# A change to a kernel

A Trainium2 kernel in raw Bass for eight cores. Each change is traced through the code before it is run; then its result is given, and at the end why.

## The inputs

From the reference program:

~~~python
kernel_name = 'mk_decoder_preln_d4_seqx_r8_9e159d'
~~~

The reference program's inputs, by name, type and shape, before any split over the cores:

~~~text
x: float32 [8, 256, 128]
ctx_1024: float32 [8, 64, 128]
mask_1xSxS2_if1: int32 [1, 256, 64]
L0_attn_Wq: float32 [128, 128]
L0_attn_Wk: float32 [128, 128]
L0_attn_Wv: float32 [128, 128]
L0_attn_Wo: float32 [128, 128]
L0_attn_norm_w: float32 [16]
L0_xattn_Wq: float32 [128, 128]
L0_xattn_bq: float32 [128]
L0_xattn_Wk: float32 [128, 128]
L0_xattn_bk: float32 [128]
L0_xattn_Wv: float32 [128, 128]
L0_xattn_bv: float32 [128]
L0_xattn_Wo: float32 [128, 128]
L0_xattn_bo: float32 [128]
L0_ffn_weight: float32 [128, 128]
L0_ffn_bias: float32 [128]
L1_attn_W_kv: float32 [128, 32]
L1_attn_g_kv: float32 [32]
L1_attn_W_kdec: float32 [32, 128]
L1_attn_W_vdec: float32 [32, 128]
L1_attn_W_q: float32 [128, 64]
L1_attn_W_qdec: float32 [64, 128]
L1_attn_W_krope: float32 [128, 512]
L1_attn_W_qrope: float32 [64, 512]
L1_attn_W_o: float32 [128, 128]
L1_ffn_centroids: float32 [16, 128]
L1_ffn_expert_biases: float32 [16]
L1_ffn_Wr: float32 [16, 128, 128]
L1_ffn_br: float32 [16, 128]
L1_ffn_Ws: float32 [2, 128, 128]
L1_ffn_bs: float32 [2, 128]
L2_attn_q_proj_weight: float32 [128, 128]
L2_attn_k_proj_weight: float32 [128, 128]
L2_attn_v_proj_weight: float32 [128, 128]
L2_attn_o_proj_weight: float32 [128, 128]
L2_xattn_Wq: float32 [128, 128]
L2_xattn_bq: float32 [128]
L2_xattn_Wk: float32 [128, 128]
L2_xattn_bk: float32 [128]
L2_xattn_Wv: float32 [128, 128]
L2_xattn_bv: float32 [128]
L2_xattn_Wo: float32 [128, 128]
L2_xattn_bo: float32 [128]
L2_ffn_router_w: float32 [64, 128]
L2_ffn_e_bias: float32 [64]
L2_ffn_gate_w: float32 [64, 128, 64]
L2_ffn_up_w: float32 [64, 128, 64]
L2_ffn_down_w: float32 [64, 64, 128]
L2_ffn_sh_gate_w: float32 [128, 256]
L2_ffn_sh_up_w: float32 [128, 256]
L2_ffn_sh_down_w: float32 [256, 128]
L3_attn_wq: float32 [128, 128]
L3_attn_wk: float32 [128, 128]
L3_attn_wv: float32 [128, 128]
L3_attn_wo: float32 [128, 128]
L3_attn_norm1_w: float32 [128]
L3_attn_norm2_w: float32 [128]
L3_attn_w1: float32 [512, 128]
L3_attn_w2: float32 [128, 512]
L3_attn_w3: float32 [512, 128]
L3_xattn_Wq: float32 [128, 128]
L3_xattn_bq: float32 [128]
L3_xattn_Aq: float32 [16, 128]
L3_xattn_Bq: float32 [128, 16]
L3_xattn_Wf: float32 [256, 128]
L3_xattn_bf: float32 [256]
L3_xattn_Af: float32 [16, 128]
L3_xattn_Bf: float32 [256, 16]
L3_xattn_Wp: float32 [128, 128]
L3_xattn_bp: float32 [128]
L3_xattn_Ap: float32 [16, 128]
L3_xattn_Bp: float32 [128, 16]
L3_ffn_Wr: float32 [8, 128]
L3_ffn_W1: float32 [8, 512, 128]
L3_ffn_b1: float32 [8, 512]
L3_ffn_W2: float32 [8, 128, 512]
L3_ffn_b2: float32 [8, 128]
~~~

## The kernel

This version passes the check below. Parts that the changes do not touch are left out, as marked.

~~~python
from contextlib import ExitStack, contextmanager
import numpy as np
import concourse.bass as bass
from concourse import mybir
F32 = mybir.dt.float32
F32R = mybir.dt.float32r
BF16 = mybir.dt.bfloat16
I32 = mybir.dt.int32
ALU = mybir.AluOpType
ACT = mybir.ActivationFunctionType
X = mybir.AxisListType.X
ds = bass.ds
P = 128
ALL = 8
# ... lines 15 to 17 left out
ALL_TILES = ALL * T
# ... lines 19 to 125 left out
def linear_attention_and_cross(nc, net):
    H, D, G = 8, 16, 2
    J = H // G
    DUO, FIRST = 2, 4
# ... lines 130 to 132 left out
    CROSS, TT, PREPARE = ALL // DUO, DUO * T, ALL
# ... lines 134 to 137 left out
    with layer(nc, net, "l0a") as (sem, sb):
# ... lines 139 to 153 left out
        x_kT, x_vT, key_map = sb("x_kT", [P, ALL * C]), sb("x_vT", [P, ALL * C]), sb("key_map", [P, ALL * C])
        key_bias, masked_bias, row_keep = sb("key_bias", [P, ALL * C]), sb("masked_bias", [P, ALL, T, C]), sb("row_keep", [P, CROSS, TT, C])
        values = sb("values", [C, ALL, P])
# ... lines 157 to 174 left out
        kv_psum, kq_psum, kv_ready, kq_ready = sem("kv_psum"), sem("kq_psum"), sem("kv_ready"), sem("kq_ready")
# ... lines 176 to 180 left out
        V_READS, KQ_READS = 3, 3
# ... lines 182 to 187 left out
        kv_ps, w_ps = ps[:, 7, 0:3 * P], ps[:, 6, 0:3 * P]
        amax_ps = ps[:, 5, 0:P]
        ctx_ps, x_k_ps, x_v_ps, map_ps, bias_ps, values_ps = ps[:, 0, :], ps[:, 1, :], ps[:, 2, :], ps[:, 3, :], ps[:, 0, :], ps[0:C, 1:3, :]
        def x_hT_ps(c):
            return ps[:, 6 + c % 2, :]
        def x_s_ps(c):
            return ps[:, (0, 3)[c % 2], 0:TT * C]
        def x_pT_ps(c):
            return ps[0:C, 1 + c % 2, :]
        def x_y_ps(c):
            return ps[:, 4 + c % 2, :]
        with nc.Block(no_gpsimd_drain=True) as block:
            @block.gpsimd
            def _(pool):
                pool.memset(net.zeros_bf[:], 0.0).then_inc(zeroed, 1)
                pool.memset(v1[:], 0.0).then_inc(cleared, 1)
                pool.memset(state[:], 0.0).then_inc(cleared, 1)
                pool.wait_ge(cleared, 2)
                def counts(b):
                    pool.wait_ge(scaled, 1 if T * (b + 1) <= FIRST else 2)
                    if b > 1:
                        pool.wait_ge(o_psum, b - 1)
                    pool.tensor_copy(v1[:, b % 2, :, :, D:E1], net.rstd[:, b * T:(b + 1) * T].unsqueeze(2).unsqueeze(3).to_broadcast([P, T, H, 1])).then_inc(counted, 1)
                for b in range(2):
                    counts(b)
                for b in range(ALL):
                    duo = b // DUO
                    rows = slice(b % DUO * T * H, (b % DUO + 1) * T * H)
                    pool.wait_ge(raw_ready, b + 1)
                    if duo > 1:
                        pool.wait_ge(rms_step, rms_steps * (duo - 1))
                    pool.tensor_tensor(sq[:, duo % 2, rows], raw[:, duo % 2, rows], raw[:, duo % 2, rows], ALU.mult).then_inc(squared, 1)
                    if b + 2 < ALL:
                        counts(b + 2)
                    if b == 2:
                        make_constants(pool, net, made)
                    if b % DUO == DUO - 1:
                        pool.wait_ge(rms_step, rms_steps * (duo + 1))
                        pool.wait_ge(onT_psum, duo)
                        pool.tensor_tensor(on[:], raw[:, duo % 2, :, 0:D], rms[:].unsqueeze(2).to_broadcast([P, ROWS, D]), ALU.mult).then_inc(on_ready, 1)
                both = [m[:].unsqueeze(1).to_broadcast([P, DUO, T, C]) for m in (keep, penalty)]
                pool.wait_ge(mask_ready, 2)
                pool.wait_ge(map_ready, 2)
                for c in range(CROSS):
                    own = slice(DUO * c, DUO * (c + 1))
                    bias = key_bias[:, DUO * c * C:DUO * (c + 1) * C].rearrange("p (j c) -> p j c", j=DUO).unsqueeze(2).to_broadcast([P, DUO, T, C])
                    pool.tensor_tensor(masked_bias[:, own], bias, both[0], ALU.mult).then_inc(bias_step, 1)
                    pool.wait_ge(bias_step, c + 1)
                    pool.tensor_tensor(masked_bias[:, own], masked_bias[:, own], both[1], ALU.add).then_inc(masked_ready, 1)
                    pool.wait_ge(x_norm_step, norm_steps(EARLY) + (norm_steps(TT) if c == CROSS - 1 else 0))
                    scale = net.rstd[:, c * TT:(c + 1) * TT].rearrange("p (j t) -> p j t", j=DUO).unsqueeze(3).to_broadcast([P, DUO, T, C])
                    pool.tensor_tensor(row_keep[:, c].rearrange("p (j t) c -> p j t c", j=DUO), scale, both[0], ALU.mult).then_inc(keep_ready, 1)
                pool.wait_ge(ctx_ready, 1)
                for j in range(2):
                    pool.tensor_copy(net.ctxT2[:, :, j * C:(j + 1) * C], net.ctxT[:, 0:B * C].rearrange("p (b c) -> p b c", c=C)).then_inc(doubled, 1)
                for c in range(CROSS):
                    pool.wait_ge(x_tail_step, 3 * TT * (c + 1))
                    if c > 1:
                        pool.wait_ge(ends_ready, c - 1)
                    tiles = slice(c * TT, (c + 1) * TT)
                    pool.tensor_tensor(x_centred[:, c % 2], net.x[:, tiles, :], net.mean[:, tiles].unsqueeze(2).to_broadcast([P, TT, P]),
                                       ALU.subtract).then_inc(row_centred, 1)
                pool.wait_ge(doubled, 2)
            @block.tensor
            def _(pe):
                pe.wait_ge(zeroed, 1)
                keep_warm(pe, net, 14)
                pe.wait_ge(net.loaded["L0_attn"], 16)
                pe.wait_ge(centring_ready, 1)
                pe.matmul(w_ps[:, 0:2 * P], centring[:], w["Wkv"], start=True, stop=True)
                pe.matmul(w_ps[:, 2 * P:3 * P], centring[:], w["Wq"], start=True, stop=True).then_inc(w_psum, 1)
                w_k, w_kv, w_v, w_q = W[:, 0:P], W[:, 0:2 * P], W[:, P:2 * P], W[:, 2 * P:3 * P]
                def state_turn(b):
                    if b == 0:
                        pe.wait_ge(amax_ready, 1)
                        pe.transpose(amax_ps, amax[:].to_broadcast([P, P]), ident).then_inc(amax_psum, 1)
                    pe.wait_ge(counted, b + 1)
                    pe.wait_ge(kq_ready, KQ_READS * (b + 1))
                    pe.wait_ge(kv_ready, V_READS * (b + 1))
                    pe.matmul(state_ps.rearrange("p (h e) -> p h e", e=E1), k0[:, b % 2], v1[:, b % 2, 0, :, 0:E1],
# ... lines 268 to 273 stand in the diff
                            for i in range(4):
# ... lines 275 to 280 stand in the diff
                    pe.wait_ge(oT_ready, b + 1)
                    pe.wait_ge(raw_ready, b)
                    if b > DUO:
                        pe.wait_ge(tail_step, tail_steps * ((b - 1) // DUO - 1) + 1)
                    for t in range(T):
                        for g in range(G):
                            last = pe.transpose(oTT_ps[:, (t * G + g) * P:(t * G + g + 1) * P],
                                                oT[:, g * S + t * P:g * S + (t + 1) * P], ident)
                    last.then_inc(oTT_psum, 1)
                def project_turn(b):
                    pe.wait_ge(w_ready, 1)
                    pe.wait_ge(net.loaded[f"xT{b * X_LOADS // ALL}"], 16)
                    pe.wait_ge(kv_ready, V_READS * b)
                    tokens = [slice((b * T + t) * P, (b * T + t + 1) * P) for t in range(T)]
                    both = slice(b * S, (b + 1) * S)
                    pe.matmul(kv_ps[:, 0:2 * P], net.xT[:, tokens[0]], w_kv, start=True, stop=True)
                    pe.matmul(kv_ps[:, 2 * P:3 * P], net.xT[:, tokens[1]], w_v, start=True, stop=True).then_inc(kv_psum, 1)
                    pe.wait_ge(state_ready, b)
                    pe.matmul(kq_ps[:, 0:S], w_k, net.xT[:, both], start=True, stop=True)
                    pe.matmul(kq_ps[:, S:2 * S], w_q, net.xT[:, both], start=True, stop=True).then_inc(kq_psum, 1)
                def output_turn(b):
                    def products(g, t):
                        for j in range(J):
                            last = pe.matmul(o_ps[32 * j:32 * j + 32, g * S + t * P:g * S + (t + 1) * P], v1[:, b % 2, t, g * J + j, :],
                                             sT[:, t, g * J + j, :], start=(t == 0), stop=(t == 0 or g == G - 1))
                        return last
                    pe.wait_ge(oT_ready, b)
                    pe.wait_ge(s_ready, T * b + 1)
                    for g in range(G):
                        products(g, 0)
                    pe.wait_ge(state_ready, b + 1)
                    for g in range(G):
                        pe.matmul(o_ps[:, g * S + P:(g + 1) * S], state[:, g * J:(g + 1) * J, :].rearrange("p j e -> p (j e)"), q[:, b % 2, P:S],
                                  start=(g == 0), stop=False)
                    pe.wait_ge(s_ready, T * b + 2)
                    for g in range(G):
                        last = products(g, 1)
                    last.then_inc(o_psum, 1)
                def columns_turn(b):
                    if b % DUO == DUO - 1:
                        duo = b // DUO
                        pe.wait_ge(on_ready, duo + 1)
                        pe.wait_ge(raw_ready, min(b + 2, ALL))
                        for t in range(DUO * T):
                            last = pe.transpose(onT_ps[:, t * P:(t + 1) * P], on[:, t * H:(t + 1) * H, :].rearrange("p h d -> p (h d)"), ident)
                        last.then_inc(onT_psum, 1)
                def final_turn(b):
                    if b % DUO == DUO - 1:
                        pe.wait_ge(wo_ready, 1)
                        pe.wait_ge(onT_ready, b // DUO + 1)
                        for t in range(DUO * T):
                            last = pe.matmul(y_ps[:, t * P:(t + 1) * P], onT[:, t * P:(t + 1) * P], Wo[:], start=True, stop=True)
                        last.then_inc(y_psum, 1)
                def context_turn(_):
                    pe.wait_ge(net.loaded["ctx"], 16)
                    pe.wait_ge(net.loaded["L0_xattn"], 16)
                    pe.wait_ge(s_ready, T * ALL)
                    for n in range(ALL * C // P):
                        last = pe.transpose(ctx_ps[:, n * P:(n + 1) * P], net.ctx[:, n, :], ident)
                    last.then_inc(ctx_psum, 1)
                    pe.wait_ge(ctx_ready, 1)
                    pe.matmul(x_k_ps, wx["Wk"], net.ctxT[:], start=True, stop=True).then_inc(x_kv_psum, 1)
                    pe.matmul(x_v_ps, wx["Wv"], net.ctxT[:], start=True, stop=True).then_inc(x_kv_psum, 1)
                def map_turn(_):
                    pe.wait_ge(x_k_ready, 1)
                    pe.wait_ge(q_centred, 3)
                    pe.matmul(map_ps, WqT[:], x_kT[:], start=True, stop=True).then_inc(map_psum, 1)
                    pe.matmul(bias_ps, wx["bq"].to_broadcast([P, P]), x_kT[:], start=True, stop=True).then_inc(map_psum, 1)
                def values_turn(_):
                    pe.wait_ge(x_v_ready, 1)
                    for b in range(ALL):
                        last = pe.matmul(values_ps[:, b // 4, (b % 4) * P:(b % 4 + 1) * P], x_vT[:, b * C:(b + 1) * C], wx["Wo"], start=True, stop=True)
                    last.then_inc(values_psum, 1)
                def x_input_turn(c):
                    pe.wait_ge(tail_step, tail_steps * c + 1)
                    if c > 1:
                        pe.wait_ge(x_hT_ready, c - 1)
                    if c == 0:
                        pe.wait_ge(state_ready, ALL)
                    if c == 1:
                        pe.wait_ge(kv_ready, V_READS * ALL)
                    for t in range(TT):
                        last = pe.transpose(x_hT_ps(c)[:, t * P:(t + 1) * P], net.x[:, c * TT + t, :], ident)
                    last.then_inc(x_hT_psum, 1)
                def x_score_turn(c):
                    if c == 0:
                        pe.wait_ge(map_ready, 2)
                    if c > 1:
                        pe.wait_ge(x_s_step, 2 * (c - 2) + 1)
                    keep_warm(pe, net, FILL if c else 0, (0, 3)[c % 2])
                    pe.wait_ge(x_hT_ready, c + 1)
                    for t in range(TT):
                        own = slice((DUO * c + t // T) * C, (DUO * c + t // T + 1) * C)
                        last = pe.matmul(x_s_ps(c)[:, t * C:(t + 1) * C], x_hT[:, c % 2, t * P:(t + 1) * P], key_map[:, own], start=True, stop=True)
                    last.then_inc(x_s_psum, 1)
                def x_probs_turn(c):
                    if c == 0:
                        pe.wait_ge(values_ready, 1)
                    if c > 1:
                        pe.wait_ge(x_pT_ready, c - 1)
                    keep_warm(pe, net, FILL, 1 + c % 2)
                    pe.wait_ge(x_p_ready, TT * (c + 1))
                    for t in range(TT):
                        last = pe.transpose(x_pT_ps(c)[:, t * P:(t + 1) * P], x_p[:, c % 2, t, :], ident)
                    last.then_inc(x_pT_psum, 1)
                def x_output_turn(c):
                    if c == 0:
                        pe.wait_ge(oT_ready, ALL)
                    if c == 1:
                        pe.wait_ge(tail_step, tail_steps * CROSS)
                    if c > 1:
                        pe.wait_ge(x_tail_step, 3 * TT * (c - 2) + TT)
                    keep_warm(pe, net, FILL, 4 + c % 2)
                    pe.wait_ge(x_pT_ready, c + 1)
                    for t in range(TT):
# ... lines 396 to 402 stand in the diff
            @block.scalar
            def _(act):
                def rows_turn(b):
                    duo = b // DUO
                    act.wait_ge(oTT_psum, b + 1)
                    if duo > 1:
                        act.wait_ge(on_ready, duo - 1)
                    act.copy(raw[:, duo % 2, b % DUO * T * H:(b % DUO + 1) * T * H],
                             oTT_ps.rearrange("p (h e) -> p h e", e=32)[:, :, 0:E1]).then_inc(raw_ready, 1)
                def project_turn(b):
                    def values():
                        act.wait_ge(kv_psum, b + 1)
                        act.wait_ge(scaled, 1 if T * (b + 1) <= FIRST else 2)
                        for t in range(T):
                            n = b * T + t
                            act.activation(v1[:, b % 2, t, :, 0:D], kv_ps[:, (t + 1) * P:(t + 2) * P].rearrange("p (h d) -> p h d", h=H), ACT.Copy,
                                           scale=rstd_squared[:, n:n + 1]).then_inc(kv_ready, 1)
                        act.copy(k0[:, b % 2], kv_ps[:, 0:P]).then_inc(kv_ready, 1)
                    if b > 0:
                        values()
                    act.wait_ge(kq_psum, b + 1)
                    for c in range(2):
                        act.activation(kz[:, b % 2, c, :], kq_ps[:, 0:S], ACT.Copy, scale=w["of_side"][:, c:c + 1]).then_inc(kq_ready, 1)
                    act.copy(q[:, b % 2], kq_ps[:, S:2 * S]).then_inc(kq_ready, 1)
                    if b == 0:
                        values()
                def output_turn(b):
                    act.wait_ge(o_psum, b + 1)
                    act.copy(oT[:], o_ps).then_inc(oT_ready, 1)
                def columns_turn(b):
                    if b % DUO == DUO - 1:
                        act.wait_ge(onT_psum, b // DUO + 1)
                        act.copy(onT[:], onT_ps).then_inc(onT_ready, 1)
                act.wait_ge(w_psum, 1)
                act.copy(W[:], w_ps).then_inc(w_ready, 1)
                act.wait_ge(net.loaded["L0_attn"], 16)
                act.activation(Wo[:], w["Wo"], ACT.Copy, scale=w["norm_w"]).then_inc(wo_ready, 1)
                act.wait_ge(cleared, 2)
                def context_turn(_):
                    act.wait_ge(ctx_psum, 1)
                    act.copy(net.ctxT[:], ctx_ps).then_inc(ctx_ready, 1)
                    act.wait_ge(net.loaded["L0_xattn"], 16)
                    act.wait_ge(x_kv_psum, 1)
                    act.activation(x_kT[:], x_k_ps, ACT.Identity, bias=wx["bk"]).then_inc(x_k_ready, 1)
                    act.wait_ge(x_kv_psum, 2)
                    act.activation(x_vT[:], x_v_ps, ACT.Identity, bias=wx["bv"]).then_inc(x_v_ready, 1)
                def map_turn(_):
                    act.wait_ge(map_psum, 1)
                    act.mul(key_map[:], map_ps, x_scale).then_inc(map_ready, 1)
                    act.wait_ge(map_psum, 2)
                    act.mul(key_bias[:], bias_ps, x_scale).then_inc(map_ready, 1)
                def x_input_turn(c):
                    act.wait_ge(x_hT_psum, c + 1)
                    if c > 1:
                        act.wait_ge(x_s_psum, c - 1)
                    act.copy(x_hT[:, c % 2], x_hT_ps(c)).then_inc(x_hT_ready, 1)
                def x_score_turn(c):
                    act.wait_ge(max_ready, c + 1)
                    if c > 1:
                        act.wait_ge(x_pT_psum, c - 1)
                        act.wait_ge(inverted, c - 1)
                    for t in range(TT):
                        act.activation(x_p[:, c % 2, t, :], x_s[:, c % 2, t, :], ACT.Exp, bias=nmax[:, c % 2, t:t + 1],
                                       accum_out=total[:, c % 2, t:t + 1]).then_inc(x_p_ready, 1)
                def x_probs_turn(c):
                    act.wait_ge(x_pT_psum, c + 1)
                    if c > 1:
                        act.wait_ge(x_y_psum, c - 1)
                    act.copy(x_pT[:, c % 2], x_pT_ps(c)).then_inc(x_pT_ready, 1)
                in_turns(act, [(-PREPARE - 3, x_probs_turn, CROSS),
                               (-1, rows_turn, ALL), (-PREPARE, context_turn, 1), (1, project_turn, ALL),
                               (-PREPARE - 1, map_turn, 1), (-PREPARE - 1, x_input_turn, CROSS),
                               (-2, columns_turn, ALL), (0, output_turn, ALL),
                               (-PREPARE - 2, x_score_turn, CROSS)])
            @block.vector
            def _(dve):
                dve.wait_ge(net.loaded["ident"], 16)
                dve.tensor_scalar(centring[:], ident, -1.0 / P, None, ALU.add).then_inc(centring_ready, 1)
                def scales(some, before):
                    norm_scales(dve, net, norm_step, some, before)
                    dve.wait_ge(norm_step, before + norm_steps(some.stop - some.start))
                    dve.tensor_scalar(floor[:, some], net.norm_a[:, some], LN_EPS, None, ALU.mult).then_inc(moments, 1)
                    dve.tensor_tensor(rstd_squared[:, some], net.rstd[:, some], net.rstd[:, some], ALU.mult).then_inc(scaled, 1)
                def statistics(first, last):
                    for n in range(first, last):
                        if n % (ALL_TILES // X_LOADS) == 0:
                            dve.wait_ge(net.loaded[f"x{n * X_LOADS // ALL_TILES}"], 16)
                        dve.bn_stats(net.stats[:, n, :], net.x[:, n, :]).then_inc(moments, 1)
                statistics(0, FIRST)
                dve.wait_ge(moments, FIRST)
                scales(slice(0, FIRST), 0)
                dve.wait_ge(net.loaded["L0_ffn"], 16)
                dve.tensor_reduce(amax[:], w8, X, ALU.max, apply_absolute_value=True).then_inc(amax_ready, 1)
                quantising = Steps(dve, quant_step, 0, SCALE_STEPS + 1 + QUANT_STEPS)
                dve.wait_ge(net.loaded["L0_attn"], 16)
                dve.wait_ge(cleared, 2)
                def scales_turn(b):
                    if b == 0:
                        statistics(FIRST, ALL_TILES)
                        dve.wait_ge(moments, ALL_TILES + 1)
                        scales(slice(FIRST, ALL_TILES), norm_steps(FIRST))
                        dve.wait_ge(moments, ALL_TILES + 2)
                def quantise_turn(b):
                    if b == 0:
                        dve.wait_ge(amax_psum, 1)
                        quantising.done(dve.tensor_reduce(amax_all[:], amax_ps, X, ALU.max))
                    elif b == 3:
                        quantising.settle()
                        fp8_scale(quantising, amax_all[:], w_scale[:], net.w_inverse[:])
                        quantising.done(dve.tensor_scalar(w_scaled[:], w8, w_scale[:], None, ALU.mult))
                        quantising.settle()
                        quantise(quantising, w_scaled[:], w_power[:], net.w_quantised[:])
                        quantising.close()
                def state_turn(b):
                    dve.wait_ge(state_psum, b + 1)
                    dve.wait_ge(o_psum, b)
                    dve.tensor_tensor(state[:, :, 0:E1], state_ps.rearrange("p (h e) -> p h e", e=E1),
                                      w["of_head16"].unsqueeze(2).to_broadcast([P, H, E1]), ALU.mult).then_inc(state_ready, 1)
                def diagonal_turn(b):
                    dve.wait_ge(s_psum, b + 1)
# ... lines 523 to 528 stand in the diff
                    duo = b // DUO
                    own = Steps(dve, rms_step, duo, rms_steps)
                    dve.wait_ge(squared, DUO * (duo + 1))
                    dve.wait_ge(on_ready, duo)
                    own.done(dve.tensor_reduce(var[:], sq[:, duo % 2, :, 0:D], X, ALU.add))
                    lowest = floor[:, duo * DUO * T:(duo + 1) * DUO * T].unsqueeze(2).to_broadcast([P, DUO * T, H])
                    own.done(dve.scalar_tensor_tensor(den[:].rearrange("p (n h) -> p n h", h=H), sq[:, duo % 2, :, D].rearrange("p (n h) -> p n h", h=H),
                                                      LN_EPS, lowest, ALU.mult, ALU.max))
                    own.settle()
                    own.done(dve.scalar_tensor_tensor(var[:], var[:], 1.0 / D, den[:], ALU.mult, ALU.add))
                    own.settle()
                    inverse_root(own, var[:], rms[:], tmp[:])
                    own.close()
                def final_turn(b):
                    if b % DUO == DUO - 1:
                        duo = b // DUO
                        own = Steps(dve, tail_step, duo, tail_steps)
                        dve.wait_ge(y_psum, duo + 1)
                        residual(own, net, duo, y_ps.rearrange("p (t d) -> p t d", d=P), DUO * T)
                        own.close()
                def x_scales(some, before):
                    norm_scales(dve, net, x_norm_step, some, before)
                def early_scales_turn(_):
                    dve.wait_ge(counted, ALL)
                    dve.wait_ge(tail_step, tail_steps * (CROSS - 1))
                    x_scales(slice(0, EARLY), 0)
                def mask_turn(_):
                    dve.wait_ge(net.loaded["mask"], 16)
                    dve.tensor_scalar(keep[:], net.mask[:], 0, None, ALU.not_equal).then_inc(mask_ready, 1)
                    dve.wait_ge(mask_ready, 1)
                    dve.tensor_scalar(penalty[:], keep[:], -1.0, 1.0e9, ALU.add, ALU.mult).then_inc(mask_ready, 1)
                def centre_turn(_):
                    dve.wait_ge(net.loaded["L0_xattn"], 16)
                    dve.bn_stats(q_mean[:, 0:6], wx["WqT"]).then_inc(q_centred, 1)
                    dve.wait_ge(q_centred, 1)
                    dve.bn_aggr(q_mean[:, 6:8], q_mean[:, 0:6]).then_inc(q_centred, 1)
                    dve.wait_ge(q_centred, 2)
                    dve.tensor_scalar(WqT[:], wx["WqT"], q_mean[:, 6:7], None, ALU.subtract).then_inc(q_centred, 1)
                def late_scales_turn(_):
                    dve.wait_ge(tail_step, tail_steps * CROSS)
                    x_scales(slice(EARLY, ALL_TILES), norm_steps(EARLY))
                def values_turn(_):
                    dve.wait_ge(values_psum, 1)
                    dve.tensor_tensor(values[:], values_ps.rearrange("c a (b d) -> c (a b) d", d=P),
                                      wx["bo"][0:C].unsqueeze(1).to_broadcast([C, ALL, P]), ALU.add).then_inc(values_ready, 1)
                def x_score_turn(c):
                    own = Steps(dve, x_s_step, c, 2)
                    by_row = x_s[:, c % 2].rearrange("p t c -> p (t c)")
                    dve.wait_ge(x_s_psum, c + 1)
                    dve.wait_ge(keep_ready, c + 1)
                    if c > 1:
                        dve.wait_ge(x_p_ready, TT * (c - 1))
                    own.done(dve.tensor_tensor(by_row, x_s_ps(c), row_keep[:, c].rearrange("p t c -> p (t c)"), ALU.mult))
                    own.settle()
                    dve.wait_ge(masked_ready, c + 1)
                    own.done(dve.tensor_tensor(by_row, by_row, masked_bias[:, DUO * c:DUO * (c + 1)].rearrange("p b t c -> p (b t c)"), ALU.add))
                    own.settle()
                    own.close()
                    dve.tensor_reduce(nmax[:, c % 2], x_s[:, c % 2], X, ALU.max, negate=True).then_inc(max_ready, 1)
                def x_final_turn(c):
                    dve.wait_ge(x_p_ready, TT * (c + 1))
                    dve.reciprocal(x_rden[:], total[:, c % 2, :]).then_inc(inverted, 1)
                    dve.wait_ge(inverted, c + 1)
                    dve.wait_ge(x_y_psum, c + 1)
                    own = Steps(dve, x_tail_step, c, 3 * TT)
                    for t in range(TT):
                        rows = net.x[:, c * TT + t, :]
                        own.done(dve.scalar_tensor_tensor(rows, x_y_ps(c)[:, t * P:(t + 1) * P], x_rden[:, t:t + 1], rows, ALU.mult, ALU.add))
                    for t in range(TT):
                        dve.wait_ge(x_tail_step, own.turn * own.per_turn + t + 1)
                        own.done(dve.bn_stats(net.stats[:, c * TT + t, :], net.x[:, c * TT + t, :]))
                    for t in range(TT):
                        dve.wait_ge(x_tail_step, own.turn * own.per_turn + TT + t + 1)
                        own.done(dve.bn_aggr(net.moments[:, c * TT + t, :], net.stats[:, c * TT + t, :]))
                    own.close()
                def ffn_scales(some, before):
                    own = Steps(dve, f_norm_step, 1, before)
                    v = net.norm_a[:, some]
                    own.done(dve.tensor_scalar(v, net.var[:, some], 1.0, LN_EPS, ALU.mult, ALU.add))
                    own.settle()
                    inverse_root(own, v, net.rstd[:, some], net.norm_b[:, some])
                def early_ffn_turn(_):
                    dve.wait_ge(x_tail_step, 3 * EARLY)
                    dve.wait_ge(keep_ready, CROSS)
                    ffn_scales(slice(0, EARLY), 0)
                def late_ffn_turn(_):
                    dve.wait_ge(x_tail_step, 3 * ALL_TILES)
                    ffn_scales(slice(EARLY, ALL_TILES), 1 + ROOT_STEPS)
                def x_ends_turn(c):
                    dve.wait_ge(row_centred, c + 1)
# ... lines 619 to 625 stand in the diff
SLOT = P // 2
EXPAND_AT = (1, 2, 4)
def in_turn(eng, steps, turns=B):
    leads = [lead for lead, _ in steps]
    for b in range(-max(0, *leads), turns - min(0, *leads)):
        for lead, step in steps:
            if 0 <= b + lead < turns:
                step(b + lead)
def is_first(b):
    return isinstance(b, int) and b == 0
RANK_Q, RANK_KV, ROPE, RANK_EPS = 64, 32, 32, 1e-6
def head_attention(nc, net, name, rows, pair_rope=False, latent=False):
    NARROW, WIDE = slice(0, P), slice(P, S)
    w = net.weights[name]
    ident, ident_bf = net.ident, net.ident_bf
    of_lane, ones_bf = net.of_lane, net.ones_bf
    scale = (D8 + (ROPE if latent else 0)) ** -0.5
    ps = net.psum
    with layer(nc, net, name) as (sem, sb):
        h, hT = sb("h", [P, T, P]), sb("hT", [P, S])
        qT, kT = sb("qT", [P, S]), sb("kT", [P, S])
        qz, kz = sb("qz", [P, 4, S]), sb("kz", [P, 4, S])
        p = sb("p", [P, 3, H16, P])
        nmax, rest = sb("nmax", [P, 4, H16]), sb("rest", [P, T, H16])
        mz = sb("mz", [P, T, 4 * P], BF16)
        oT = sb("oT", [P, T, 4 * P])
        rden, o = sb("rden", [P, T, H16, 1]), sb("o", [P, T, H16, D8])
        onT = sb("onT", [P, T, P])
        v1, mparts = net.v1, net.mparts
        if pair_rope:
            turned, across = sb("turned", [P, 2, S]), sb("across", [P, 2, S])
            W = sb("W", [P, 5, P])
            scaled = sem("scaled")
            q_w, q_across, k_w, k_across, v_w = (W[:, n, :] for n in range(5))
        elif latent:
            low, low_sq = sb("low", [P, S]), sb("low_sq", [P, T, RANK_KV])
            kv, kvT = sb("kv", [P, T, RANK_KV]), sb("kvT", [RANK_KV, S])
            power, power_root, power_tmp = sb("power", [P, T]), sb("power_root", [P, T]), sb("power_tmp", [P, T])
            Wkv = sb("Wkv", [RANK_KV, 2 * P])
            turned, across = sb("turned", [P, 2, 4, S]), sb("across", [P, 2, 4, S])
            q_rope, k_rope = sb("q_rope", [P, 4, S]), sb("k_rope", [P, 4, S])
            scaled, kv_psum, low_psum, low_ready, squared = sem("scaled"), sem("kv_psum"), sem("low_psum"), sem("low_ready"), sem("squared")
            root_step, kv_ready, kvT_psum, kvT_ready = sem("root_step"), sem("kv_ready"), sem("kvT_psum"), sem("kvT_ready")
            rope_psum, turned_ready, roped = sem("rope_psum"), sem("turned_ready"), sem("roped")
        else:
            q_w, k_w, v_w = w["Wq"], w["Wk"], w["Wv"]
        norm_step, h_ready, hT_psum, hT_ready = sem("norm_step"), sem("h_ready"), sem("hT_psum"), sem("hT_ready")
        k_psum, q_psum, v_psum = sem("k_psum"), sem("q_psum"), sem("v_psum")
        rope_step, q_ready, k_ready, kz_ready, qz_ready, v_ready = (
            sem("rope_step"), sem("q_ready"), sem("k_ready"), sem("kz_ready"), sem("qz_ready"), sem("v_ready"))
        s1_psum, s1_read, m_step, mT_psum, mz_ready = sem("s1_psum"), sem("s1_read"), sem("m_step"), sem("mT_psum"), sem("mz_ready")
        s2_psum, s2_read, o_psum, oT_ready, oTT_psum = sem("s2_psum"), sem("s2_read"), sem("o_psum"), sem("oT_ready"), sem("oTT_psum")
        inverted, on_ready, onT_psum, onT_ready, y_psum = sem("inverted"), sem("on_ready"), sem("onT_psum"), sem("onT_ready"), sem("y_psum")
        kept, tail_step = sem("kept"), sem("tail_step")
        hT_ps, q_ps, k_ps, v_ps = ps[:, 4, 0:S], ps[:, 5, :], ps[:, 6, :], ps[:, 7, 0:T * P]
        if latent:
            hT_ps, q_ps, k_ps, v_ps = ps[:, 6, 0:S], ps[:, 0, :], ps[:, 2, :], ps[:, 3, 0:T * P]
            kv_ps, low_ps, kvT_ps = ps[:, 5, 0:T * RANK_KV], ps[:, 7, 0:S], ps[0:RANK_KV, 1, 0:S]
            rope_ps = tuple(tuple(ps[:, at:at + 2, :].rearrange("p a (g s) -> p (a g) s", s=S) for at in banks) for banks in ((0, 2), (6, 4)))
        mT_ps = ps[:, 7, :].bitcast(BF16)[:, 0:4 * P]
        out_ps = (ps[:, 1, :], ps[:, 0, :])
        rows_ps = (ps[:, 3, :], ps[:, 2, :])
        cols_ps, y_ps = (ps[:, 5, 0:P], ps[:, 4, 0:P]), (ps[:, 7, 0:P], ps[:, 6, 0:P])
        def lane(i):
            return slice(32 * i, 32 * i + 32)
        with nc.Block(no_gpsimd_drain=True) as block:
            @block.gpsimd
            def _(pool):
                if latent:
                    pool.wait_ge(turned_ready, 2)
                    pool.tensor_tensor(k_rope[:], turned[:, 0], across[:, 0], ALU.add).then_inc(roped, 1)
                pool.wait_ge(q_ready, 1)
                pool.tensor_tensor(qz[:], qT[:].unsqueeze(1).to_broadcast([P, 4, S]), of_lane.unsqueeze(2).to_broadcast([P, 4, S]),
                                   ALU.mult).then_inc(qz_ready, 1)
                if pair_rope:
                    for t in range(T):
                        pool.tensor_scalar(net.y[:, t, :], net.x[:, t, :], net.mean[:, t:t + 1], net.rstd[:, t:t + 1],
                                           ALU.subtract, ALU.mult).then_inc(kept, 1)
            @block.tensor
            def _(pe):
# ... lines 706 to 747 left out
                def rows_turn(t):
# ... lines 749 to 832 left out
                rows_turn(1)
                rows_turn(0)
# ... lines 835 to 1755 left out
def quantised_linear(nc, net):
# ... lines 1757 to 1759 left out
    with layer(nc, net, "L0_ffn") as (sem, sb):
# ... lines 1761 to 1775 left out
        with nc.Block(no_gpsimd_drain=True) as block:
# ... lines 1777 to 1802 left out
            def _(dve):
# ... lines 1804 to 1815 left out
                def quantise_turn(b):
# ... lines 1817 to 1832 left out
                in_turn(dve, [(1, quantise_turn), (0, final_turn)], TURNS)
# ... lines 1834 to 1868 left out
def prologue(nc, net, held):
# ... lines 1870 to 1876 left out
    net.ctxT = keep("ctxT", [P, ALL * C], F32)
# ... lines 1878 to 1886 left out
def program(nc, inputs, fields, out, names=tuple(LAYERS)):
    with ExitStack() as held:
# ... lines 1889 to 1903 left out
        net.ctx = held.enter_context(nc.sbuf_tensor("ctx", [P, ALL * C // P, P], F32))
# ... lines 1905 to 2095 left out
~~~

## The check

Each version is built for the chip and then run in the instruction-level simulator with its race detector on. The run must end, and the outputs must be finite and agree with the reference within bounds. A version can fail by a data race, a semaphore race, a deadlock, NaN or inf, wrong values, a read of memory that it has not written, or a refusal by the build. The simulator fills memory that was never written with NaN and refuses most reads of bytes that still belong to an earlier tile. The race detector takes semaphore waits and drains, with what follows from them, as order. Queue order serves between TensorE's matmuls and transposes, except in the row-tile case below; on another engine it does not order a compute instruction's write after an earlier compute instruction's read, whatever the distance. It also counts as data races, when nothing orders them, two engines on one PSUM bank and 32-partition quadrant, reads included; two matmuls from different row tiles of one tiling mode into one bank and quadrant; and two Pool instructions in which different Q7 cores both read or both write the same 16 partitions, the cores being counted from each operand's start partition. A wait on an engine's compute instruction covers its earlier compute instructions. Most reads of SBUF or PSUM bytes last written under another tensor's name are refused, padding included.

## Change 1, to the kernel above

~~~diff
--- before.py
+++ after.py
@@ -268,6 +268,7 @@
                               start=True, stop=True).then_inc(state_psum, 1)
                 def diagonal_turn(b):
                     pe.wait_ge(s_ready, T * b)
+                    pe.wait_ge(kq_ready, KQ_READS * (b + 1))
                     for t in range(T):
                         tokens = slice(t * P, (t + 1) * P)
                         for c in range(2):
@@ -275,6 +276,13 @@
                                 last = pe.matmul(ps[:, i, (2 * t + c) * P:(2 * t + c + 1) * P], kz[lane(i), b % 2, c, tokens], q[lane(i), b % 2, tokens],
                                                  start=True, stop=True)
                     last.then_inc(s_psum, 1)
+                def open_turn(b):
+                    if b == 0:
+                        diagonal_turn(b)
+                        state_turn(b)
+                    else:
+                        state_turn(b)
+                        diagonal_turn(b)
                 def rows_turn(b):
                     if b == 0:
                         pe.wait_ge(quant_step, 1)
@@ -396,7 +404,7 @@
                         last = pe.matmul(x_y_ps(c)[:, t * P:(t + 1) * P], x_pT[:, c % 2, t * P:(t + 1) * P], values[:, DUO * c + t // T, :], start=True, stop=True)
                     last.then_inc(x_y_psum, 1)
                 in_turns(pe, [(-PREPARE - 2, x_score_turn, CROSS), (-PREPARE - 3, x_probs_turn, CROSS),
-                              (0, state_turn, ALL), (0, diagonal_turn, ALL), (-1, rows_turn, ALL),
+                              (0, open_turn, ALL), (-1, rows_turn, ALL),
                               (-PREPARE, context_turn, 1), (1, project_turn, ALL), (-PREPARE - 1, map_turn, 1), (-PREPARE - 1, x_input_turn, CROSS),
                               (-2, columns_turn, ALL), (-PREPARE - 1, values_turn, 1), (0, output_turn, ALL), (-2, final_turn, ALL),
                               (-PREPARE - 3, x_output_turn, CROSS)])
@@ -523,6 +531,13 @@
                     for t in range(T):
                         dve.tensor_tensor(sT[:, t].rearrange("p (a c) s -> p a c s", c=2), scores(t),
                                           tril_kq.unsqueeze(1).unsqueeze(1).to_broadcast([P, 4, 2, P]), ALU.mult).then_inc(s_ready, 1)
+                def open_turn(b):
+                    if b == 0:
+                        diagonal_turn(b)
+                        state_turn(b)
+                    else:
+                        state_turn(b)
+                        diagonal_turn(b)
                 def rows_turn(b):
                     if b % DUO != DUO - 1:
                         return
@@ -619,7 +634,7 @@
                     dve.tensor_reduce(net.ends[:, c * TT:(c + 1) * TT], x_centred[:, c % 2], X, ALU.max, apply_absolute_value=True).then_inc(ends_ready, 1)
                 in_turns(dve, [(-PREPARE - 2, x_score_turn, CROSS), (-PREPARE - 2, late_scales_turn, 1), (-PREPARE - CROSS - 3, late_ffn_turn, 1), (-PREPARE - 4, x_ends_turn, CROSS),
                                (-PREPARE - 3, x_final_turn, CROSS), (-PREPARE - CROSS - 1, early_ffn_turn, 1),
-                               (0, state_turn, ALL), (0, diagonal_turn, ALL), (0, quantise_turn, ALL), (0, scales_turn, ALL), (-PREPARE, early_scales_turn, 1), (-1, rows_turn, ALL),
+                               (0, open_turn, ALL), (0, quantise_turn, ALL), (0, scales_turn, ALL), (-PREPARE, early_scales_turn, 1), (-1, rows_turn, ALL),
                                (-PREPARE, mask_turn, 1), (-PREPARE + 1, centre_turn, 1), (-PREPARE - 1, values_turn, 1), (-2, final_turn, ALL)])
 H16, D8 = 16, 8
 PAIRS = H16 // 2
~~~

### Trace

1. The hunks, in order.
- PE `diagonal_turn(b)`: gains `pe.wait_ge(kq_ready, KQ_READS * (b + 1))`. It touches semaphore kq_ready, ahead of the score matmuls into banks 0 to 3.
- PE `open_turn(b)`: runs diagonal then state for b = 0, and state then diagonal otherwise. It touches amax_ps (bank 5), state_ps, the score banks, s_psum and state_psum.
- PE `in_turns`: `(0, open_turn, ALL)` replaces two adjacent entries.
- DVE `open_turn(b)`: the same swap for b = 0. It touches sT, state, s_ready and state_ready.
- DVE `in_turns`: the same replacement.

2. Schedule. The two replaced entries were adjacent, both with lead 0 and count ALL = 8, so `open_turn` runs them in the same place. For b = 1 to 7 the instruction order on both engines is unchanged, apart from one PE wait. That wait asks for 3*(b+1) on kq_ready, which `state_turn(b)` has just met, so it adds nothing there. Only trip 0 differs.

3. Operands of the first scores. Does PE read kz and q before ACT has written them? The old order got this from the kq_ready wait in `state_turn`. Now the diagonal has its own: KQ_READS * 1 = 3. ACT `project_turn(0)` gives two increments on the kz activations (c = 0, 1) and one on the copy of q, which makes 3. These cover every kz and q element of slot 0 that the matmuls name. The new wait closes it.

4. Is the count 3 reachable without PE going further? ACT at b = 0 waits `kq_psum` 1 and does the three kq reads before `values()`. PE raises kq_psum in `project_turn(0)`, lead 1, which is run in the turn before. Its waits are w_ready, the xT load, kv_ready 0 and state_ready 0. None depends on trip 0 of open_turn, so the wait is met.

5. PE then runs `state_turn(0)`: amax_ready 1, counted 1, kq_ready 3, kv_ready 3.
- amax_ready comes from DVE before its turns begin.
- counted 1 needs `scaled` 1, also from DVE's opening code.
- kv_ready 3 comes from ACT `values()`: T = 2 activations (`tokens[0]` and `tokens[1]` are the two tiles, and V_READS is 3) and one copy of k0, after kv_psum 1 and scaled 1.

No wait here needs DVE's diagonal.

6. DVE trip 0. `diagonal_turn(0)` waits s_psum 1, which PE raises first in its new order. It writes sT for t = 0 and 1, so s_ready reaches 2. Then `state_turn(0)` waits state_psum 1 and o_psum 0, and raises state_ready 1. Then `quantise_turn(0)` waits amax_psum 1, raised by PE ahead of state_psum. Could both engines wait on each other? PE's next waits on DVE are in `project_turn(1)`, `pe.wait_ge(state_ready, 1)`, and `output_turn(0)`, s_ready 1, state_ready 1, s_ready 2. All are produced by DVE's two pieces, whose inputs PE has already issued. There is no cycle.

A mixed order would have been a danger: had only one engine been swapped, DVE could wait on state_psum first. That would still end, since PE's state step does not wait for DVE's diagonal. Both were swapped in any case.

7. WAR on sT. Only one buffer of sT is visible, indexed by t and not by b. PE `output_turn(b-1)` reads sT and raises o_psum b; DVE must not overwrite sT earlier. The wait that orders it is `dve.wait_ge(o_psum, b)` in DVE `state_turn(b)`, ahead of the diagonal in the same queue. If the swap held for every b, this would be lost. It holds only for b = 0, where no earlier output exists. For b = 1, state_turn(1) waits o_psum 1 before diagonal_turn(1) writes sT. Closed.

8. PSUM conflicts in trip 0. The new overlap is DVE reading scores in banks 0 to 3 while PE performs the amax transpose and the state matmul. amax_ps is bank 5, which is disjoint. The definition of state_ps is left out. Could it be in banks 0 to 3? In trip 1 of the unchanged order, DVE reads state_ps in state_turn(1) while PE goes straight on to the score matmuls, whose wait is only s_ready 2 (plus kq_ready). Nothing orders those writes against that read, so the passing version would collide if a bank were shared. `x_input_turn(0)`, writing bank 6, waits state_ready ALL, which agrees with state_ps in bank 6. It is not in banks 0 to 3.

9. kq_ps is also not printed. PE `project_turn(1)` may write it after state_ready 1. With the new order, DVE's diagonal 0 is before that increment and so is covered by it, which is stricter than before. The state matmul itself waits for kq_ready 3, so if it shares a bank with kq_ps, ACT's reads are over.

10. ACT overlap. ACT `values()` reads kv_ps in bank 7 while PE writes scores and DVE reads banks 0 to 3. Different banks, and v1 and k0 are not read by the diagonal. The state matmul, which does read k0 and v1, keeps counted and kv_ready. Is any earlier reader of banks 0 to 3 now left unordered? The earlier matmuls printed are keep_warm, on PE, and w_ps (6), kv_ps (7) and kq_ps, none with a non-PE reader in banks 0 to 3 visible. The chain kq_psum, ACT, kq_ready 3 also means those PE instructions have completed, so no row-tile overlap with keep_warm remains.

11. Row tiles inside the diagonal: lane(i) is row group i and the output is bank i, so different row groups write different banks. The state matmul now follows score matmuls instead of preceding them; it uses all partitions and a bank outside 0 to 3. The Trainium skill states that matmuls start and complete in program order, so state_psum and s_psum arrive as counted.

12. DVE inputs moved earlier: tril_kq and the scores. L0_attn and cleared are awaited before the turns, and s_psum covers the scores. DVE `state` is written after cleared 2, so the Pool memset is ordered. `output_turn(0)` on PE waits state_ready 1 before reading state, and s_ready counts 1 and 2 still mean t = 0 and t = 1. For trip 1, PE waits s_ready 2 before overwriting the scores. In trip 7 it asks 14, after seven pairs.

13. Semaphores: every one touched keeps a single incrementing engine in queue order, and no increment was added or removed. The added wait uses a monotonic count, so no new semaphore race arises.

14. Forecast. No fault was found. The riskiest new access is DVE's read of banks 0 to 3 beside PE's state(0) write into the unprinted state_ps, closed by the unordered overlap in trip 1 of the passing order and by x_input_turn's bank 6 wait. The early kz and q reads are closed by the added kq_ready wait. The version should pass.

Verdict before the run: it passes the check (chance of passing: 95 in 100).

### Result

The version passed the check. It also gave the right result on a Trainium2 chip.

## Why change 1 passed

A near version read memory that it had not written, or went out of bounds:

~~~text
RuntimeError: Attempt to read data for sbuf tensor l0a_kz (id: 57) accessed memory that's uninitialized
~~~

From that version to this one:

~~~diff
--- before.py
+++ after.py
@@ -269,4 +269,5 @@
                 def diagonal_turn(b):
                     pe.wait_ge(s_ready, T * b)
+                    pe.wait_ge(kq_ready, KQ_READS * (b + 1))
                     for t in range(T):
                         tokens = slice(t * P, (t + 1) * P)
~~~

The swap at `b == 0` puts `diagonal_turn(0)` ahead of `state_turn(0)` on PE. Before the change, the only printed wait on kq_ready ahead of the first score matmuls was in `state_turn`: `pe.wait_ge(kq_ready, KQ_READS * (b + 1))`. The diagonal's other wait, `pe.wait_ge(s_ready, T * b)`, asks for 0 in trip 0 and holds nothing back. The matmuls read `kz[lane(i), b % 2, c, tokens]` and `q[lane(i), b % 2, tokens]`, which ACT writes in `project_turn(0)`: two `activation` calls into kz and one `copy` into q, three increments of kq_ready.

The added wait asks for 3 in trip 0, so all three writes have completed. The near version differs by that line alone and stopped with "sbuf tensor l0a_kz ... uninitialized": PE reached the first scores before ACT had written kz. The deciding rule comes from the code and the message: engines run unsynchronised, and a reordered reader must bring its producer's wait with it, unless another wait that its engine has made already covers the producer's write.

For b from 1 to 7 the order stays state then diagonal, so `dve.wait_ge(o_psum, b)` in DVE's `state_turn` still precedes the rewrite of sT. In trip 0 there is no earlier output to protect.

The trace in hindsight. Step 3 decided it: it named the lost kq_ready wait and counted 2 + 1 = 3, as the near version's message bears out for kz. Step 6's aside, "That would still end", concerns a one-sided swap and is not run.

Steps 8 and 9 rested on left-out definitions of `state_ps` and `kq_ps`; step 8 inferred disjoint banks from the passing order. The pass settles in the simulator that no bank conflict arises. Step 10 spoke only of readers visible in print. Step 7 has one false sentence: with the swap at every b the order on sT would not be lost. PE issues `output_turn(b-1)` ahead of `diagonal_turn(b)`, and a wait on an engine's compute instruction covers its earlier compute instructions, so DVE's `dve.wait_ge(s_psum, b + 1)` also covers those reads of sT. The o_psum wait is a second order on them, not the only one. Step 7's conclusion for this version stands.

To carry over. When a step is moved ahead of another on one engine's queue, list the waits that the overtaken step made for it, and check that the moved step makes each one itself or that another wait its engine has made covers the same accesses, especially in trip 0 where a count of `T * b` is zero.
